# A change to a kernel

A Trainium2 kernel in raw Bass. Each change is traced through the code before it is run; then its result is given, and at the end why.

## The inputs

From the reference program:

~~~python
kernel_name = 'mk_gnn_preln_d2_gnn_r32_c69fe7'
~~~

The reference program's inputs, by name, type and shape:

~~~text
x: float32 [3125, 64]
src: int32 [103125]
dst: int32 [103125]
edge_weight: float32 [103125]
L0_gnn_W: float32 [64, 128]
L0_gnn_bn_gamma: float32 [64]
L0_gnn_bn_beta: float32 [64]
L0_gnn_bn_mean: float32 [64]
L0_gnn_bn_var: float32 [64]
L1_gnn_manifold_weights: float32 [11]
~~~

## The kernel

This version passes the check below. Parts that the changes do not touch are left out, as marked.

~~~python
from contextlib import ExitStack
import concourse.bass as bass
from concourse import mybir
F32 = mybir.dt.float32
F16 = mybir.dt.float16
I32 = mybir.dt.int32
I16 = mybir.dt.int16
ALU = mybir.AluOpType
ACT = mybir.ActivationFunctionType
AX = mybir.AxisListType
N = 3125
C = 64
P = 125
NJ = N // P
E = 103125
T = E // P
G = 11
SLOTS = 3
NG = T // G
BODY = NG // SLOTS
OH = 3
WIDE = 4
BUNDLES = [tuple(range(k, min(k + WIDE, G))) for k in range(0, G, WIDE)]
NB = len(BUNDLES)
PIECES = [(0, 6), (6, G)]
WINDOW = P
TROWS = T // G
Q_UP = 256.0
CHUNK = 500
BPC = CHUNK // P
CHUNKS = [(c * CHUNK, min(CHUNK, N - c * CHUNK)) for c in range(-(-N // CHUNK))]
NC = len(CHUNKS)
LAYERS = 10
UJ = 5
NQ = NJ // UJ
RESIDENT = (1, 4)
STREAMED = (NC - 1) * (NQ - len(RESIDENT))
RING = 3
LN_EPS = 1e-5
BN_EPS = 1e-5
NORM_EPS = 1e-8
W_UP = 512.0
RSQRT_MAGIC = float(0x5F3759DF)
A_HI = 2.0 ** -11
H_UP = 4096.0
UNSCALE = 1.0 / (W_UP * A_HI * H_UP)
def gnn_kernel(nc, x_d, src_d, dst_d, ew_d, w_d, gamma_d, beta_d, mean_d, var_d, mix_d, out_d):
    p_d = nc.dram_tensor("p_rows", (N, C), F32, kind="Internal").ap()
    q_d = nc.dram_tensor("q_rows", (N + 1, C), F32, kind="Internal").ap()
    q16_d = nc.dram_tensor("q_halves", (N, 2 * C), F16, kind="Internal").ap()
    key_d = nc.dram_tensor("key_rows", (T, P), F32, kind="Internal").ap()
    adj_d = nc.dram_tensor("adjacency", (N * N + WIDE * P, 1), F32, kind="Internal").ap()
    adj_rows = adj_d[0:N * N, :].rearrange("(j p d) o -> p j (d o)", p=P, d=N)
    split_d = nc.dram_tensor("split_units", (STREAMED, P, UJ * 2 * CHUNK), F16, kind="Internal").ap()
    ctx = ExitStack()
    with ctx:
        def sb(name, shape, dt):
            return ctx.enter_context(nc.sbuf_tensor(name, shape, dt))
        def sem(name):
            return ctx.enter_context(nc.semaphore(name))
        ps = [ctx.enter_context(nc.psum_tensor(f"bank{b}", [128, 512], F32)) for b in range(8)]
        z_acc = sb("z_acc", [P, NJ, C], F32)
        mix = sb("mix", [P, LAYERS + 1], F32)
        fold = sb("fold", [128, C], F32)
        hh_all = sb("hh_all", [P, 4, NJ, 2 * C], F16)
        hh = [[hh_all[:, 2 * a + s] for s in range(2)] for a in range(2)]
        stage0 = sb("stage0", [P, UJ * CHUNK], F32)
        UNIT = UJ * 2 * CHUNK
        LAST = NJ * 2 * P
        n_res = (NC - 1) * len(RESIDENT)
        ARENA = (n_res + RING) * UNIT + LAST
        arena = sb("arena", [P, ARENA], F16)
        res = [arena[:, k * UNIT:(k + 1) * UNIT].rearrange("p (j h d) -> p j h d", j=UJ, h=2) for k in range(n_res)]
        last_adj = arena[:, n_res * UNIT:n_res * UNIT + LAST].rearrange("p (j h d) -> p j h d", j=NJ, h=2)
        ring = [arena[:, n_res * UNIT + LAST + k * UNIT:n_res * UNIT + LAST + (k + 1) * UNIT]
                .rearrange("p (j h d) -> p j h d", j=UJ, h=2) for k in range(RING)]
        stage = [stage0[:, :]] + [arena[:, a0:a0 + UNIT].bitcast(F32)
                                  for a0 in (ARENA - UNIT, n_res * UNIT, (n_res - 1) * UNIT)]
        at = [0]
        def carve(shape, dt):
            n = 1
            for s in shape:
                n *= s
            halves = n if dt in (F16, I16) else 2 * n
            at[0] += at[0] % 2
            v = arena[:, at[0]:at[0] + halves]
            at[0] += halves
            assert at[0] <= ARENA
            v = v if dt == F16 else v.bitcast(dt)
            if len(shape) == 2:
                v = v.rearrange("p (a b) -> p a b", b=shape[1])
            return v
        src_f = carve([T], F32)
        dst_f = carve([T], F32)
        w_up = carve([T], F32)
        key_f = carve([T], F32)
        to_spare = carve([T], F32)
        in_window = carve([T], F32)
        cols = carve([T], F32)
        q_index = carve([T], I32)
        w16 = carve([T, 2], F16)
        window_node = carve([NG], F32)
        first_node = carve([NG], F32)
        first_i = carve([NG], I32)
        outside = carve([1], I32)
        inside = carve([1], F32)
        iota16 = carve([N + 1], I16)
        onehot = [carve([N + 1], F16) for _ in range(OH)]
        ident = carve([P], F32)
        ones = carve([P], F32)
        before = carve([WIDE, P], F16)
        iota_sq = carve([P], I32)
        spare_i = carve([1], I32)
        spare_f = carve([1], F32)
        row_f = carve([1], F32)
        rows_at = at[0]
        keyrow = [carve([G, P], F32) for _ in range(SLOTS)]
        dstrow = [carve([G, P], I32) for _ in range(SLOTS)]
        rows = [arena[:, rows_at + k * 2 * G * P:rows_at + (k + 1) * 2 * G * P].bitcast(F32)
                .rearrange("p (a b) -> p a b", b=P) for k in range(6)]
        src_row_i, dst_row_i, w_row, src_row, dst_row, key_row = rows
        src_row_i, dst_row_i = src_row_i.bitcast(I32), dst_row_i.bitcast(I32)
        pick_dst = [carve([G, P], F16) for _ in range(SLOTS)]
        REP = sum(len(b) * (len(b) + 1) // 2 * P for b in BUNDLES)
        repeat = carve([REP], F16)
        count = [carve([G], F32) for _ in range(SLOTS)]
        shift = carve([G], F32)
        src_x = [carve([G], I32) for _ in range(SLOTS)]
        q_x = carve([G], I32)
        adj_x = [carve([G], I32) for _ in range(SLOTS)]
        src_c = [carve([G], F32) for _ in range(SLOTS)]
        key_c = carve([G], F32)
        node_c = carve([1], F32)
        w16_c = [carve([G, 2], F16) for _ in range(SLOTS)]
        later = [carve([2 * G], F32) for _ in range(SLOTS)]
        w_sum = [carve([G], F32) for _ in range(SLOTS)]
        q_window = [carve([2 * C], F16) for _ in range(SLOTS)]
        gathers_at = at[0]
        p_g = [carve([G, C], F32) for _ in range(SLOTS)]
        msg = [carve([G, C], F32) for _ in range(SLOTS)]
        norm_s, norm_c = (hh_all[:, k].rearrange("p j c -> p (j c)").bitcast(F32).rearrange("p (j c) -> p j c", c=C)
                          for k in (2, 3))
        h0t = arena[:, gathers_at:gathers_at + 2 * N].bitcast(F32)
        assert at[0] >= gathers_at + 2 * N
        msg16 = [carve([G, 2 * C], F16) for _ in range(SLOTS)]
        zeros = carve([N], F32)
        zeros16 = carve([128 + CHUNK], F16)
        pq = hh_all[:, 0:2].rearrange("p a j c -> p (a j c)").bitcast(F32).rearrange("p (j c) -> p j c", c=2 * C)
        q16 = hh_all[:, 2]
        w_nat = carve([2 * C], F32)
        w_t = carve([2 * C], F32)
        w_fold = carve([2 * C], F32)
        bn = carve([4, C], F32)
        inv = carve([C], F32)
        bias = carve([C], F32)
        halves_sb = [sb(f"halves_sb{k}", [128, CHUNK], F32) for k in range(2)]
        stat = [sb(f"stat{k}", [P, NJ], F32) for k in range(4)]
        square = sb("square", [P, BPC * C], F32)
        h_new = sb("h_new", [P, BPC * C], F32)
        n_sq = [sb(f"n_sq{k}", [P, BPC], F32) for k in range(2)]
        n_eps = [sb(f"n_eps{k}", [P, BPC], F32) for k in range(2)]
        n_tanh = [sb(f"n_tanh{k}", [P, BPC], F32) for k in range(2)]
        factor = [sb(f"factor{k}", [P, BPC], F32) for k in range(2)]
        iota_fold = halves_sb[1][:, 0:C].bitcast(I32)
        fold_b = halves_sb[0][:, 0:C]
        edges_loaded, x_loaded, bn_loaded, mix_loaded, w_loaded = (
            sem(n) for n in ("edges_loaded", "x_loaded", "bn_loaded", "mix_loaded", "w_loaded"))
        iotas_ready, ident_ready, zeros_ready = sem("iotas_ready"), sem("ident_ready"), sem("zeros_ready")
        zero_filled = sem("zero_filled")
        key_ready, rows_turned, columns_copied, columns_ready, key_stored = (
            sem(n) for n in ("key_ready", "rows_turned", "columns_copied", "columns_ready", "key_stored"))
        firsts_ready, firsts_spread, inside_ready, inside_summed, windows_ready = (
            sem(n) for n in ("firsts_ready", "firsts_spread", "inside_ready", "inside_summed", "windows_ready"))
        window_made, window_out = sem("window_made"), sem("window_out")
        q_ready, q_step, q_landed = sem("q_ready"), sem("q_step"), sem("q_landed")
        h0_ready, h0_turned, h0t_copied = sem("h0_ready"), sem("h0_turned"), sem("h0t_copied")
        w_turned, w_folded, pq_made, pq_ready, pq_stored = (
            sem("w_turned"), sem("w_folded"), sem("pq_made"), sem("pq_ready"), sem("pq_stored"))
        dve_step = sem("dve_step")
        keyrow_loaded = [sem(f"keyrow_loaded{s}") for s in range(SLOTS)]
        gathered = [sem(f"gathered{s}") for s in range(SLOTS)]
        keyrow_free, bundles_begun, groups_begun, repeat_ready, repeat_out, prep_ready = (
            sem("keyrow_free"), sem("bundles_begun"), sem("groups_begun"), sem("repeat_ready"), sem("repeat_out"), sem("prep_ready"))
        scattered = sem("scattered")
        pre_ready, msg_hi_ready, msg_ready = sem("pre_ready"), sem("msg_hi_ready"), sem("msg_ready")
        msg_done = sem("msg_done")
        pq_copied = sem("pq_copied")
        onehot_ready, onehot_free = sem("onehot_ready"), sem("onehot_free")
        out0_ready, out0_copied, out0_turned, out0_added = (
            sem("out0_ready"), sem("out0_copied"), sem("out0_turned"), sem("out0_added"))
        h1_ready = sem("h1_ready")
        adj_loaded = [sem(f"adj_loaded{k}") for k in range(len(stage))]
        adj_hi_ready, adj_split, stage_free = sem("adj_hi_ready"), sem("adj_split"), sem("stage_free")
        unit_stored = [sem(f"unit_stored{k}") for k in range(2)]
        streamed = [sem(f"streamed{k}") for k in range(RING)]
        unit_used = sem("unit_used")
        product_ready, bank_free, turned, squared, eps_ready, tanh_ready, new_ready, hi_ready, hh_ready = (
            sem(n) for n in ("product_ready", "bank_free", "turned", "squared", "eps_ready", "tanh_ready",
                             "new_ready", "hi_ready", "hh_ready"))
        out_stored = sem("out_stored")
        block = ctx.enter_context(nc.Block())
        units = [(c, q) for c in range(NC - 1) for q in range(NQ)]
        streamed_of = {}
        resident_of = {}
        for c, q in units:
            if q in RESIDENT:
                resident_of[c, q] = len(resident_of)
            else:
                streamed_of[c, q] = len(streamed_of)
        SPLITS = [(c, q, UJ * q, UJ) for c, q in units] + [(NC - 1, 0, 0, 20), (NC - 1, 1, 20, 5)]
        STAGE = [k % len(stage) if k < len(SPLITS) - 4 else k % 2 for k in range(len(SPLITS))]
        def split_out(c, q):
            if c == NC - 1:
                return last_adj[:, 20 * q:20 + 5 * q]
            return res[resident_of[c, q]] if (c, q) in resident_of else ring[streamed_of[c, q] % 2]
        @block.sync
        def _(sp):
# ... lines 218 to 221 left out
            sp.dma_start(w_nat[0:C, :], w_d).then_inc(w_loaded, 16)
            for k, dram in enumerate((gamma_d, beta_d, mean_d, var_d)):
                sp.dma_start(bn[:, k, :], dram.partition_broadcast(P)).then_inc(bn_loaded, 16)
            sp.dma_start(mix[:], mix_d.partition_broadcast(P)).then_inc(mix_loaded, 16)
# ... lines 226 to 230 left out
            sp.wait_ge(zeros_ready, 1)
            sp.dma_start(q_d[N:N + 1, :], zeros[0:1, 0:C]).then_inc(pq_stored, 16)
            sp.dma_start(q16_d.rearrange("(j p) c -> p j c", p=P), q16).then_inc(pq_stored, 16)
            sp.wait_ge(pq_stored, 64)
# ... lines 235 to 237 left out
            key_flat = key_d.rearrange("t p -> (t p)")
            with sp.Fori(0, BODY) as i:
                for s in range(SLOTS):
                    g = i * SLOTS + s
                    node = sp.value_load(first_i[0:1, bass.ds(g, 1)], min_val=0, max_val=N - WINDOW)
                    sp.wait_ge(keyrow_free, g + 1)
                    for p0, p1 in PARTS:
                        sp.dma_start(keyrow[s][p0:p1].rearrange("p a b -> p (a b)"),
                                     key_flat[bass.ds(g * (G * P), G * P)].partition_broadcast(p1 - p0)
                                     ).then_inc(keyrow_loaded[s], 16)
                        sp.dma_start(dstrow[s][p0:p1].rearrange("p a b -> p (a b)"),
                                     dst_d[bass.ds(g * (G * P), G * P)].partition_broadcast(p1 - p0)
                                     ).then_inc(keyrow_loaded[s], 16)
                    sp.wait_ge(window_out, g * 2 + 2)
                    sp.dma_start(q_window[s][0:WINDOW, :], q16_d[bass.ds(node, WINDOW), :]).then_inc(keyrow_loaded[s], 16)
            sp.wait_ge(scattered, 16 * T + 16)
            for k, (c, q, j0, nj) in enumerate(SPLITS):
                d0, nd = CHUNKS[c]
                if k == 1:
                    sp.wait_ge(out0_ready, 1)
                if STAGE[k] in STAGE[:k]:
                    sp.wait_ge(stage_free, max(m for m in range(k) if STAGE[m] == STAGE[k]) + 1)
                for p0, p1 in PARTS:
                    sp.dma_start(stage[STAGE[k]][p0:p1, 0:nj * nd].rearrange("p (j d) -> p j d", d=nd),
                                 adj_rows[p0:p1, j0:j0 + nj, d0:d0 + nd]).then_inc(adj_loaded[STAGE[k]], 16)
            sp.wait_ge(unit_stored[0], 32 * (STREAMED - STREAMED // 2))
            sp.wait_ge(unit_stored[1], 32 * (STREAMED // 2))
            sp.wait_ge(stage_free, len(SPLITS))
            sp.wait_ge(unit_used, RING + STREAMED)
            def stream(i, r0):
                for v in range(STREAMED):
                    sp.wait_ge(unit_used, i * (2 * STREAMED) + (r0 * STREAMED + v + 1))
                    for p0, p1 in PARTS:
                        sp.dma_start(ring[v % RING][p0:p1].rearrange("p j h d -> p (j h d)"),
                                     split_d[v, p0:p1]).then_inc(streamed[v % RING], 16)
            stream(0, 1)
            with sp.Fori(0, LAYERS // 2 - 1) as i:
                stream(i, 2)
                stream(i, 3)
            sp.wait_ge(hh_ready, NC * (LAYERS + 1))
            sp.dma_start(out_d.rearrange("(j p) c -> p j c", p=P), z_acc[:]).then_inc(out_stored, 16)
            sp.wait_ge(out_stored, 16)
        @block.gpsimd
        def _(pool):
            nc.gpsimd.iota(iota16, pattern=[[1, N + 1]], base=0, channel_multiplier=0).then_inc(iotas_ready, 1)
            nc.gpsimd.iota(iota_sq, pattern=[[1, P]], base=0, channel_multiplier=-1).then_inc(iotas_ready, 1)
            nc.gpsimd.iota(spare_i, pattern=[[1, 1]], base=N * N, channel_multiplier=1).then_inc(iotas_ready, 1)
            nc.gpsimd.iota(iota_fold, pattern=[[1, C]], base=0, channel_multiplier=-1).then_inc(iotas_ready, 1)
            pool.sem_inc(bundles_begun, 2 * NB)
            pool.wait_ge(zeros_ready, 1)
            nc.gpsimd.dma_start(adj_d[N * N:N * N + WIDE * P, :].rearrange("(p a) o -> p (a o)", a=WIDE), zeros[:, 0:WIDE]
                                ).then_inc(scattered, 16)
            pool.wait_ge(pq_stored, 64)
            pool.wait_ge(windows_ready, 1)
            some_outside = pool.value_load(outside[0:1, 0:1], min_val=0, max_val=E)
            def group(i, s):
                pool.wait_ge(prep_ready, i * SLOTS + (s + 1))
                pool.sem_inc(groups_begun, 1)
                for bundle in BUNDLES:
                    for k in bundle:
                        nc.gpsimd.indirect_dma_start(
                            out=p_g[s][:, k, :], out_offset=None, in_=p_d,
                            in_offset=bass.IndirectOffsetOnAxis(ap=src_x[s][:, k:k + 1], axis=0)
                        ).then_inc(gathered[s], 16)
                    if bundle == BUNDLES[0]:
                        pool.wait_ge(zero_filled, 32 * NJ)
                    pool.wait_ge(scattered, i * (SLOTS * G * 16) + (s * G + bundle[0]) * 16 + 16)
                    pool.sem_inc(bundles_begun, 1)
                    for k in bundle:
                        nc.gpsimd.indirect_dma_start(
                            out=adj_d, out_offset=bass.IndirectOffsetOnAxis(ap=adj_x[s][:, k:k + 1], axis=0),
                            in_=w_sum[s][:, k:k + 1], in_offset=None, compute_op=ALU.add).then_inc(scattered, 16)
                g = i * SLOTS + s
                with pool.If(some_outside > 0):
                    nc.gpsimd.tensor_copy(q_x, q_index[:, bass.ds(g * G, G)]).then_inc(q_step, 1)
                    pool.wait_ge(q_step, g + 1)
                    pool.wait_ge(gathered[s], i * (16 * G) + 16 * G)
                    pool.sem_inc(groups_begun, 1)
                    for k in range(G):
                        nc.gpsimd.indirect_dma_start(
                            out=p_g[s][:, k, :], out_offset=None, in_=q_d,
                            in_offset=bass.IndirectOffsetOnAxis(ap=q_x[:, k:k + 1], axis=0),
                            compute_op=ALU.add).then_inc(q_landed, 16)
                    pool.wait_ge(q_landed, g * (16 * G) + 16 * G)
                pool.sem_inc(q_ready, 1)
            with nc.gpsimd.Fori(0, BODY) as i:
                for s in range(SLOTS):
                    group(i, s)
        @block.scalar
        def _(act):
            act.sem_inc(window_out, 2 * SLOTS)
            act.wait_ge(zeros_ready, 1)
            for j in range(NJ):
                if j == NJ // 2:
                    act.wait_ge(keyrow_loaded[1], 80)
                for p0, p1 in PARTS:
                    nc.scalar.dma_start(adj_rows[p0:p1, j, :], zeros[p0:p1]).then_inc(zero_filled, 16)
            def window_rows(g, s, piece):
                k0, k1 = PIECES[piece]
                act.wait_ge(window_made, g * 2 + (piece + 1))
                if piece == 0:
                    nc.scalar.activation(later[s], ps[7][0:P, REP_AT:REP_AT + 2 * G], ACT.Copy).then_inc(repeat_out, 1)
                nc.scalar.activation(msg[s][:, k0:k1, :],
                                     ps[7][0:P, 0:(k1 - k0) * C].rearrange("p (k c) -> p k c", c=C),
                                     ACT.Copy, scale=1.0 / Q_UP).then_inc(window_out, 1)
            def message(g, s):
                act.wait_ge(pre_ready, g + 1)
                nc.scalar.activation(msg[s], msg[s], ACT.Silu).then_inc(msg_done, 1)
                act.wait_ge(msg_done, g + 1)
                nc.scalar.activation(msg16[s][:, :, 0:C], msg[s], ACT.Copy).then_inc(msg_hi_ready, 1)
            for g in range(2):
                window_rows(g, g, 0)
                window_rows(g, g, 1)
            with nc.scalar.Fori(0, BODY - 1) as i:
                for s in range(SLOTS):
                    message(i * SLOTS + s, s)
                    window_rows(i * SLOTS + (s + 2), (s + 2) % SLOTS, 0)
                    window_rows(i * SLOTS + (s + 2), (s + 2) % SLOTS, 1)
            for s in range(SLOTS):
                g = (BODY - 1) * SLOTS + s
                message(g, s)
                if g + 2 < NG:
                    window_rows(g + 2, (s + 2) % SLOTS, 0)
                    window_rows(g + 2, (s + 2) % SLOTS, 1)
            act.wait_ge(out0_ready, 1)
            for c, (d0, nd) in enumerate(CHUNKS):
                if c >= 2:
                    act.wait_ge(out0_turned, c - 1)
                nc.scalar.activation(halves_sb[c % 2][:, 0:nd], ps[c][:, 0:nd], ACT.Copy).then_inc(out0_copied, 1)
            def high_half(k):
                c, q, j0, nj = SPLITS[k]
                nd = CHUNKS[c][1]
                act.wait_ge(adj_loaded[STAGE[k]], 32 * STAGE[:k + 1].count(STAGE[k]))
                if (c, q) in streamed_of and streamed_of[c, q] >= 2:
                    v = streamed_of[c, q]
                    act.wait_ge(unit_stored[v % 2], 32 * (v // 2))
                    act.wait_ge(unit_used, RING + v - 1)
                if k == len(SPLITS) - 3:
                    act.wait_ge(stage_free, k - 1)
                nc.scalar.activation(split_out(c, q)[:, :, 0, :],
                                     stage[STAGE[k]][:, 0:nj * nd].rearrange("p (j d) -> p j d", d=nd),
                                     ACT.Copy, scale=A_HI).then_inc(adj_hi_ready, 1)
            def store_unit(k):
                if SPLITS[k][:2] in streamed_of:
                    v = streamed_of[SPLITS[k][:2]]
                    act.wait_ge(adj_split, k + 1)
                    for p0, p1 in PARTS:
                        nc.scalar.dma_start(split_d[v, p0:p1],
                                            ring[v % 2][p0:p1].rearrange("p j h d -> p (j h d)")
                                            ).then_inc(unit_stored[v % 2], 16)
            high_half(0)
            high_half(1)
            act.wait_ge(h1_ready, 1)
            nc.scalar.activation(hh[0][0][:, :, 0:C], norm_c, ACT.Copy, scale=H_UP).then_inc(hi_ready, 1)
            act.wait_ge(hh_ready, NC)
            act.sem_inc(bank_free, NC)
            store_unit(0)
            def new_values(i, r0, c):
                d0, nd = CHUNKS[c]
                kk = r0 * NC + c
                k = i * (2 * NC) + kk
                b = kk % 2
                w = nd // P * C
                act.wait_ge(product_ready, k + 1)
                nc.scalar.activation(halves_sb[b][:, 0:nd], ps[ACC[c]][:, 0:nd], ACT.Copy,
                                     scale=UNSCALE).then_inc(bank_free, 1)
                act.wait_ge(turned, k + 1)
                nc.scalar.activation(square[:, 0:w], ps[TURN[c]][0:P, 0:w], ACT.Square).then_inc(squared, 1)
                act.wait_ge(eps_ready, k + 1)
                nc.scalar.activation(n_tanh[b][:, 0:nd // P], n_eps[b][:, 0:nd // P], ACT.Tanh).then_inc(tanh_ready, 1)
                act.wait_ge(new_ready, k + 1)
                nc.scalar.activation(hh[1 - r0 % 2][0][:, d0 // P:(d0 + nd) // P, 0:C],
                                     h_new[:, 0:w].rearrange("p (j c) -> p j c", c=C), ACT.Copy,
                                     scale=H_UP).then_inc(hi_ready, 1)
# ... lines 412 to 417 left out
            for c in range(NC):
                new_values(0, 1, c)
            with nc.scalar.Fori(0, LAYERS // 2 - 1) as i:
                for r0 in (2, 3):
                    for c in range(NC):
                        new_values(i, r0, c)
        @block.vector
        def _(dve):
            done = [0]
            def link(ins):
                done[0] += 1
                ins.then_inc(dve_step, 1)
                dve.wait_ge(dve_step, done[0])
            def rsqrt(did, y, t, v):
                yi = y.bitcast(I32)
                did(nc.vector.tensor_scalar(yi, v.bitcast(I32), 1, None, ALU.logical_shift_right))
                did(nc.vector.tensor_scalar(yi, yi, -1.0, RSQRT_MAGIC, ALU.mult, ALU.add))
                for _ in range(3):
                    did(nc.vector.scalar_tensor_tensor(out=t, in0=y, scalar=-0.5, in1=y, op0=ALU.mult, op1=ALU.mult))
                    did(nc.vector.tensor_tensor(t, t, v, ALU.mult))
                    did(nc.vector.scalar_tensor_tensor(out=y, in0=t, scalar=1.5, in1=y, op0=ALU.add, op1=ALU.mult))
            def layernorm_relu(x, out, sq):
                mean, var, neg, rstd = (s[:, :] for s in stat)
                wide = (lambda v: v.unsqueeze(2).to_broadcast([P, NJ, C]))
                link(nc.vector.tensor_reduce(out=mean, in_=x, axis=AX.X, op=ALU.add))
                link(nc.vector.tensor_scalar(neg, mean, -1.0 / C, None, ALU.mult))
                link(nc.vector.tensor_tensor(out, x, wide(neg), ALU.add))
                link(nc.vector.tensor_tensor(sq, out, out, ALU.mult))
                link(nc.vector.tensor_reduce(out=var, in_=sq, axis=AX.X, op=ALU.add))
                link(nc.vector.tensor_scalar(neg, var, 1.0 / C, LN_EPS, ALU.mult, ALU.add))
                rsqrt(link, rstd, mean, neg)
                link(nc.vector.tensor_tensor(sq, out, wide(rstd), ALU.mult))
                return nc.vector.tensor_scalar(out, sq, 0.0, None, ALU.max)
            dve.sem_inc(keyrow_free, SLOTS)
            dve.sem_inc(onehot_ready, 1)
            nc.vector.memset(zeros, 0.0).then_inc(zeros_ready, 1)
            nc.vector.memset(zeros16, 0.0).then_inc(zeros_ready, 1)
            dve.wait_ge(x_loaded, 16)
# ... lines 456 to 461 left out
            link(nc.vector.tensor_copy(spare_f, spare_i))
            nc.vector.tensor_scalar(row_f, spare_f, -float(N * N), None, ALU.add)
            nc.vector.tensor_scalar(fold_b, iota_fold, -float(C), None, ALU.is_equal)
            link(nc.vector.tensor_scalar(fold[:], iota_fold, 0.0, None, ALU.is_equal))
            link(nc.vector.tensor_tensor(fold[:], fold[:], fold_b, ALU.add))
# ... lines 467 to 470 left out
            link(nc.vector.scalar_tensor_tensor(
                out=key_row[0:TROWS].rearrange("q a p -> q (a p)"),
                in0=src_row[0:TROWS].rearrange("q a p -> q (a p)"), scalar=float(N),
                in1=dst_row[0:TROWS].rearrange("q a p -> q (a p)"), op0=ALU.mult, op1=ALU.add))
            dve.sem_inc(key_ready, 1)
            for n, column in enumerate((src_f, dst_f, w_up)):
                for half, (a0, a1) in enumerate(((0, 6), (6, G))):
                    dve.wait_ge(rows_turned, 2 * n + half + 1)
                    nc.vector.tensor_copy(column[:, a0 * TROWS:a1 * TROWS],
                                          ps[2 * (n % 2) + half][0:P, 0:(a1 - a0) * TROWS]
                                          ).then_inc(columns_copied, 1)
            dve.wait_ge(columns_copied, 6)
            link(nc.vector.scalar_tensor_tensor(out=key_f, in0=src_f, scalar=float(N), in1=dst_f,
                                                op0=ALU.mult, op1=ALU.add))
            dve.sem_inc(columns_ready, 1)
            link(nc.vector.tensor_scalar(w_up, w_up, W_UP, None, ALU.mult))
            link(nc.vector.tensor_copy(w16[:, :, 0], w_up))
            link(nc.vector.tensor_tensor(w16[:, :, 1], w_up, w16[:, :, 0], ALU.subtract))
            link(nc.vector.tensor_scalar(to_spare, key_f, -1.0, spare_f, ALU.mult, ALU.add))
            for n in range(1, WIDE):
                own = to_spare.rearrange("p (g k) -> p g k", k=G)[:, :, n:G:WIDE]
                last = nc.vector.tensor_scalar(own, own, float(n * P), None, ALU.add)
            link(last)
            dve.wait_ge(firsts_spread, 1)
            link(nc.vector.tensor_scalar(first_node, ps[4][0:P, 0:NG], float(N - WINDOW), None, ALU.min))
            nc.vector.tensor_copy(first_i, first_node)
            nc.vector.tensor_scalar(window_node, first_node, row_f, None, ALU.add)
            grouped = (lambda v: v.rearrange("p (g k) -> p g k", k=G))
            link(nc.vector.tensor_tensor(grouped(cols), grouped(dst_f),
                                         first_node.unsqueeze(2).to_broadcast([P, NG, G]), ALU.subtract))
            link(nc.vector.tensor_scalar(in_window, cols, 0.0, None, ALU.is_ge))
            link(nc.vector.scalar_tensor_tensor(out=in_window, in0=cols, scalar=float(WINDOW), in1=in_window,
                                                op0=ALU.is_lt, op1=ALU.mult))
            link(nc.vector.tensor_scalar(cols, dst_f, -1.0, float(N), ALU.mult, ALU.add))
            link(nc.vector.tensor_tensor(cols, cols, in_window, ALU.mult))
            link(nc.vector.tensor_tensor(q_index, cols, dst_f, ALU.add))
            link(nc.vector.tensor_reduce(out=inside, in_=in_window, axis=AX.X, op=ALU.add))
            dve.sem_inc(inside_ready, 1)
            dve.wait_ge(inside_summed, 1)
            link(nc.vector.tensor_scalar(outside, ps[5][0:P, 0:1], -1.0, float(E), ALU.mult, ALU.add))
            dve.sem_inc(windows_ready, 1)
            dve.wait_ge(bn_loaded, 64)
            link(nc.vector.tensor_scalar(bias, bn[:, 3, :], BN_EPS, None, ALU.add))
            rsqrt(link, inv, bn[:, 3, :], bias)
            link(nc.vector.tensor_tensor(inv, inv, bn[:, 0, :], ALU.mult))
            link(nc.vector.tensor_tensor(bias, inv, bn[:, 2, :], ALU.mult))
            link(nc.vector.tensor_tensor(bias, bn[:, 1, :], bias, ALU.subtract))
            dve.wait_ge(w_turned, 1)
            link(nc.vector.tensor_copy(w_t[0:C, :], ps[3][0:C, 0:2 * C]))
            link(nc.vector.tensor_tensor(w_t[0:C, 0:C], w_t[0:C, 0:C], w_t[0:C, C:2 * C], ALU.subtract))
            nc.vector.tensor_tensor(w_fold[0:C, 0:C], w_t[0:C, 0:C], inv[0:C], ALU.mult).then_inc(w_folded, 1)
            nc.vector.tensor_tensor(w_fold[0:C, C:2 * C], w_t[0:C, C:2 * C], inv[0:C], ALU.mult).then_inc(w_folded, 1)
            for c, (d0, nd) in enumerate(CHUNKS):
                dve.wait_ge(h0_turned, c + 1)
                nc.vector.tensor_copy(h0t[0:C, d0:d0 + nd], ps[4 + c % 2][0:C, 0:nd]).then_inc(h0t_copied, 1)
            for c, (d0, nd) in enumerate(CHUNKS):
                dve.wait_ge(pq_made, c + 1)
                nj = nd // P
                got = ps[6 + c % 2][0:P, 0:nj * 2 * C].rearrange("p (j c) -> p j c", c=2 * C)
                nc.vector.tensor_tensor(pq[:, d0 // P:d0 // P + nj, 0:C], got[:, :, 0:C],
                                        bias.unsqueeze(1).to_broadcast([P, nj, C]), ALU.add)
                link(nc.vector.tensor_copy(pq[:, d0 // P:d0 // P + nj, C:2 * C], got[:, :, C:2 * C]))
                dve.sem_inc(pq_copied, 1)
            link(nc.vector.tensor_scalar(q16[:, :, 0:C], pq[:, :, C:2 * C], Q_UP, None, ALU.mult))
            link(nc.vector.scalar_tensor_tensor(out=q16[:, :, C:2 * C], in0=pq[:, :, C:2 * C], scalar=Q_UP,
                                                in1=q16[:, :, 0:C], op0=ALU.mult, op1=ALU.subtract))
            dve.sem_inc(pq_ready, 1)
            base0 = done[0]
            def counted(step0, steps):
                step = [0]
                def did(ins):
                    step[0] += 1
                    assert step[0] <= steps
                    ins.then_inc(dve_step, 1)
                    dve.wait_ge(dve_step, step0 + step[0])
                return did
            def prep_columns(g, slot_turn, s, step0, used_before=True):
                did = counted(step0, 1)
                own = bass.ds(g * G, G)
                dve.wait_ge(bundles_begun, g * NB + 1)
                if used_before:
                    dve.wait_ge(onehot_ready, (g - 2) * G + 1)
                nc.vector.tensor_copy(w16_c[s], w16[:, own, :])
                nc.vector.tensor_copy(src_x[s], src_f[:, own])
                nc.vector.tensor_copy(src_c[s], src_f[:, own])
                nc.vector.tensor_copy(node_c, window_node[:, bass.ds(g, 1)])
                did(nc.vector.tensor_copy(key_c, key_f[:, own]))
                dve.wait_ge(keyrow_loaded[s], slot_turn * 80 + 80)
            def prep_repeats(s, tiles):
                at = 0
                for bundle in BUNDLES:
                    for n, k in enumerate(bundle):
                        w = (n + 1) * P
                        if k in tiles:
                            nc.vector.scalar_tensor_tensor(
                                out=repeat[:, at:at + w],
                                in0=keyrow[s][:, bundle[0]:k + 1, :].rearrange("p a b -> p (a b)"),
                                scalar=key_c[:, k:k + 1],
                                in1=before[:, WIDE - 1 - n:WIDE, :].rearrange("p a b -> p (a b)"),
                                op0=ALU.is_equal, op1=ALU.mult, accum_out=count[s][:, k:k + 1])
                        at += w
            def prep_window(s, step0):
                counted(step0 + 1, 1)(nc.vector.tensor_scalar(pick_dst[s], dstrow[s], node_c, None, ALU.is_equal))
                dve.sem_inc(keyrow_free, 1)
                dve.sem_inc(repeat_ready, 1)
            def prep_scatter(g, s, step0):
                did = counted(step0 + 2, 4)
                own = bass.ds(g * G, G)
                did(nc.vector.scalar_tensor_tensor(out=shift, in0=count[s], scalar=1.0, in1=to_spare[:, own],
                                                   op0=ALU.min, op1=ALU.mult))
                did(nc.vector.tensor_tensor(adj_x[s], shift, key_f[:, own], ALU.add))
                dve.wait_ge(repeat_out, g + 1)
                did(nc.vector.tensor_reduce(out=shift, in_=later[s].rearrange("p (k h) -> p k h", h=2), axis=AX.X, op=ALU.add))
                did(nc.vector.tensor_tensor(w_sum[s], w_up[:, own], shift, ALU.add))
                dve.sem_inc(prep_ready, 1)
            def onehot_rows(g, s, tiles):
                for k in tiles:
                    dve.wait_ge(onehot_free, g * G + (k + 1))
                    nc.vector.tensor_scalar(onehot[(s * G + k) % OH], iota16, src_c[s][:, k:k + 1], None,
                                            ALU.is_equal).then_inc(onehot_ready, 1)
# ... lines 591 to 610 left out
            S = 6
            for g in range(2):
# ... lines 613 to 615 left out
                prep_scatter(g, g, base0 + S * g)
            with nc.vector.Fori(0, BODY - 1) as i:
                for s in range(SLOTS):
                    use(i * SLOTS + s, i, s, (i * SLOTS + (s + 2), i + (s + 2) // SLOTS, (s + 2) % SLOTS,
                                              i * (S * SLOTS) + (base0 + S * (s + 2))))
            for s in range(SLOTS):
                g = (BODY - 1) * SLOTS + s
                use(g, g // SLOTS, s, (g + 2, (g + 2) // SLOTS, (s + 2) % SLOTS, base0 + S * (g + 2))
                    if g + 2 < NG else None)
            done[0] = base0 + S * NG
            for c, (d0, nd) in enumerate(CHUNKS):
                nj = nd // P
                v = z_acc[:, d0 // P:d0 // P + nj, :]
                dve.wait_ge(out0_turned, c + 1)
                nc.vector.tensor_tensor(v, v, ps[c][0:P, 0:nj * C].rearrange("p (j c) -> p j c", c=C),
                                        ALU.add).then_inc(out0_added, 1)
            dve.wait_ge(out0_added, NC)
# ... lines 633 to 642 left out
            def low_halves(c):
                for k, (cc, q, j0, nj) in enumerate(SPLITS):
                    if cc != c:
                        continue
                    nd = CHUNKS[c][1]
                    dve.wait_ge(adj_hi_ready, k + 1)
                    o = split_out(c, q)
                    nc.vector.scalar_tensor_tensor(out=o[:, :, 1, :], in0=o[:, :, 0, :], scalar=-1.0 / A_HI,
                                                   in1=stage[STAGE[k]][:, 0:nj * nd].rearrange("p (j d) -> p j d", d=nd),
                                                   op0=ALU.mult, op1=ALU.add).then_inc(adj_split, 1)
                    dve.wait_ge(adj_split, k + 1)
                    dve.sem_inc(stage_free, 1)
            base1 = done[0]
            STEPS = 17
            def new_values(i, r0, c):
                d0, nd = CHUNKS[c]
                kk = r0 * NC + c
                k = i * (2 * NC) + kk
                b = kk % 2
                nj = nd // P
                w = nj * C
                layer = i * 2 + (r0 + 1)
                step = [0]
                def did(ins):
                    step[0] += 1
                    ins.then_inc(dve_step, 1)
                    dve.wait_ge(dve_step, i * (2 * NC * STEPS) + (base1 + kk * STEPS + step[0]))
                new = h_new[:, 0:w].rearrange("p (j c) -> p j c", c=C)
                n_s, n_e, n_t, f = (v[b][:, 0:nj] for v in (n_sq, n_eps, n_tanh, factor))
                dve.wait_ge(squared, k + 1)
                did(nc.vector.tensor_reduce(out=n_s, in_=square[:, 0:w].rearrange("p (j c) -> p j c", c=C),
                                            axis=AX.X, op=ALU.add))
                rsqrt(did, f, n_e, n_s)
                did(nc.vector.tensor_tensor(n_t, f, n_s, ALU.mult))
# ... lines 677 to 681 left out
                nc.vector.tensor_tensor(new, ps[TURN[c]][0:P, 0:w].rearrange("p (j c) -> p j c", c=C),
                                        f.unsqueeze(2).to_broadcast([P, nj, C]), ALU.mult).then_inc(new_ready, 1)
                dve.wait_ge(new_ready, k + 1)
                zc = z_acc[:, d0 // P:d0 // P + nj, :]
                nc.vector.scalar_tensor_tensor(out=zc, in0=new, scalar=mix[:, bass.ds(layer, 1)], in1=zc,
                                               op0=ALU.mult, op1=ALU.add)
                dve.wait_ge(hi_ready, k + 2)
                own = hh[1 - r0 % 2][0][:, d0 // P:d0 // P + nj, :]
                did(nc.vector.scalar_tensor_tensor(out=own[:, :, C:2 * C], in0=new, scalar=H_UP,
                                                   in1=own[:, :, 0:C], op0=ALU.mult, op1=ALU.subtract))
                did(nc.vector.tensor_scalar(hh[1 - r0 % 2][1][:, d0 // P:d0 // P + nj, :], own, A_HI, None, ALU.mult))
                dve.sem_inc(hh_ready, 1)
                assert step[0] == STEPS
# ... lines 695 to 699 left out
            for c in range(NC):
                new_values(0, 1, c)
            with nc.vector.Fori(0, LAYERS // 2 - 1) as i:
                for r0 in (2, 3):
                    for c in range(NC):
                        new_values(i, r0, c)
        @block.tensor
        def _(pe):
            pe.wait_ge(ident_ready, 1)
            pe.wait_ge(key_ready, 1)
            for n, row in enumerate((src_row, dst_row, w_row)):
                for half, (a0, a1) in enumerate(((0, 6), (6, G))):
                    if n == 2:
# ... lines 713 to 764 left out
            def window_rows(g, s, piece):
                k0, k1 = PIECES[piece]
                for k in range(k0, k1):
                    for h in range(2):
                        last = nc.tensor.matmul(ps[7][0:P, (k - k0) * C:(k - k0 + 1) * C], pick_dst[s][0:WINDOW, k, :],
                                                q_window[s][0:WINDOW, h * C:(h + 1) * C], start=(h == 0), stop=(h == 1))
                last.then_inc(window_made, 1)
            def second_piece(g, s):
                pe.wait_ge(window_out, g * 2 + (1 + 2 * SLOTS))
                window_rows(g, s, 1)
            def add_messages(g, s, tiles):
                pe.wait_ge(msg_ready, g + 1)
                for k in tiles:
                    pe.wait_ge(onehot_ready, g * G + (k + 2))
                    for c, (d0, nd) in enumerate(CHUNKS):
                        last = nc.tensor.matmul(ps[c][:, 0:nd], msg16[s][:, k, :],
                                                onehot[(s * G + k) % OH][:, d0:d0 + nd], start=False, stop=False)
                    last.then_inc(onehot_free, 1)
            def group(g, s, ahead):
                n = (s + 2) % SLOTS
                add_messages(g, s, range(0, 7))
                if ahead:
                    pe.wait_ge(window_out, g * 2 + (4 + 2 * SLOTS))
                    sum_repeats(g + 2, n)
                    window_rows(g + 2, n, 0)
                add_messages(g, s, range(7, 9))
                if ahead:
                    second_piece(g + 2, n)
                add_messages(g, s, range(9, G))
# ... lines 794 to 816 left out
            def turn(c, k, b):
                pe.wait_ge(bank_free, k + (NC + 1))
                for u in range(CHUNKS[c][1] // P):
                    last = nc.tensor.matmul(ps[TURN[c]][0:P, u * C:(u + 1) * C], halves_sb[b][:, u * P:(u + 1) * P],
                                            fold[:], start=True, stop=True)
                last.then_inc(turned, 1)
            def multiply(i, r0):
                for c, (d0, nd) in enumerate(CHUNKS):
                    kk = r0 * NC + c
                    k = i * (2 * NC) + kk
                    pe.wait_ge(bank_free, k + (NC + 1 - (3 if 3 <= c < NC - 1 else 4 if c < 3 else NC)))
                    for j in range(NJ):
                        if c == 0 and j % BPC == 0:
# ... lines 830 to 858 left out
PARTS = ((0, 112), (112, P))
REP_AT = 400
ACC = [0, 1, 2, 0, 1, 2, 3]
TURN = [4, 5, 6, 4, 5, 6, 7]
_INS = ['x', 'src', 'dst', 'edge_weight', 'L0_gnn_W', 'L0_gnn_bn_gamma', 'L0_gnn_bn_beta', 'L0_gnn_bn_mean',
        'L0_gnn_bn_var', 'L1_gnn_manifold_weights']
def kernel(**inputs):
# ... lines 866 to 871 left out
    for name in _INS:
        a = _np.ascontiguousarray(inputs[name])
        arrays[f"in_{name}_dram"] = a
        args.append(nc.dram_tensor(f"in_{name}_dram", a.shape, _mybir.dt.from_np(a.dtype), kind="ExternalInput").ap())
    args.append(nc.dram_tensor("out_0_dram", (N, C), _mybir.dt.float32, kind="ExternalOutput").ap())
# ... lines 877 to 880 left out
~~~

## The check

Each version is built for the chip and then run in the instruction-level simulator with its race detector on. The run must end, and the outputs must be finite and agree with the reference within bounds. A version can fail by a data race, a semaphore race, a deadlock, NaN or inf, wrong values, a read of memory that it has not written, or a refusal by the build. The simulator fills memory that was never written with NaN and refuses most reads of bytes that still belong to an earlier tile.

## Change 1, to the kernel above

~~~diff
--- before.py
+++ after.py
@@ -104,6 +104,8 @@
         first_i = carve([NG], I32)
         outside = carve([1], I32)
         inside = carve([1], F32)
+        beyond = carve([1], I32)
+        last_first = carve([1], F32)
         iota16 = carve([N + 1], I16)
         onehot = [carve([N + 1], F16) for _ in range(OH)]
         ident = carve([P], F32)
@@ -166,7 +168,8 @@
         edges_loaded, x_loaded, bn_loaded, mix_loaded, w_loaded = (
             sem(n) for n in ("edges_loaded", "x_loaded", "bn_loaded", "mix_loaded", "w_loaded"))
         iotas_ready, ident_ready, zeros_ready = sem("iotas_ready"), sem("ident_ready"), sem("zeros_ready")
-        zero_filled = sem("zero_filled")
+        first_zeros, other_zeros = sem("first_zeros"), [sem(f"other_zeros{k}") for k in range(2)]
+        OTHERS = NQ * (NC - 2) + 1
         key_ready, rows_turned, columns_copied, columns_ready, key_stored = (
             sem(n) for n in ("key_ready", "rows_turned", "columns_copied", "columns_ready", "key_stored"))
         firsts_ready, firsts_spread, inside_ready, inside_summed, windows_ready = (
@@ -290,6 +293,11 @@
             pool.wait_ge(pq_stored, 64)
             pool.wait_ge(windows_ready, 1)
             some_outside = pool.value_load(outside[0:1, 0:1], min_val=0, max_val=E)
+            some_beyond = pool.value_load(beyond[0:1, 0:1], min_val=0, max_val=E + N)
+            pool.wait_ge(first_zeros, 32 * NQ)
+            with pool.If(some_beyond > 0):
+                pool.wait_ge(other_zeros[0], 32 * (OTHERS - OTHERS // 2))
+                pool.wait_ge(other_zeros[1], 32 * (OTHERS // 2))
             def group(i, s):
                 pool.wait_ge(prep_ready, i * SLOTS + (s + 1))
                 pool.sem_inc(groups_begun, 1)
@@ -299,8 +307,6 @@
                             out=p_g[s][:, k, :], out_offset=None, in_=p_d,
                             in_offset=bass.IndirectOffsetOnAxis(ap=src_x[s][:, k:k + 1], axis=0)
                         ).then_inc(gathered[s], 16)
-                    if bundle == BUNDLES[0]:
-                        pool.wait_ge(zero_filled, 32 * NJ)
                     pool.wait_ge(scattered, i * (SLOTS * G * 16) + (s * G + bundle[0]) * 16 + 16)
                     pool.sem_inc(bundles_begun, 1)
                     for k in bundle:
@@ -323,15 +329,24 @@
             with nc.gpsimd.Fori(0, BODY) as i:
                 for s in range(SLOTS):
                     group(i, s)
+                pool.wait_ge(other_zeros[0], 32 * (OTHERS - OTHERS // 2))
+                pool.wait_ge(other_zeros[1], 32 * (OTHERS // 2))
         @block.scalar
         def _(act):
             act.sem_inc(window_out, 2 * SLOTS)
             act.wait_ge(zeros_ready, 1)
-            for j in range(NJ):
-                if j == NJ // 2:
-                    act.wait_ge(keyrow_loaded[1], 80)
-                for p0, p1 in PARTS:
-                    nc.scalar.dma_start(adj_rows[p0:p1, j, :], zeros[p0:p1]).then_inc(zero_filled, 16)
+            for c, (d0, nd) in enumerate(CHUNKS):
+                for q in range(NQ if c < NC - 1 else 1):
+                    if (c, q) == (3, 0):
+                        act.wait_ge(keyrow_loaded[1], 80)
+                    n = NQ * (c - 1) + q
+                    if (c, q) > (3, 0):
+                        act.wait_ge(other_zeros[n % 2], 32 * (n // 2))
+                    j0, nj = (UJ * q, UJ) if c < NC - 1 else (0, NJ)
+                    for p0, p1 in PARTS:
+                        nc.scalar.dma_start(adj_rows[p0:p1, j0:j0 + nj, d0:d0 + nd],
+                                            zeros[p0:p1, 0:nj * nd].rearrange("p (j d) -> p j d", d=nd)
+                                            ).then_inc(first_zeros if c == 0 else other_zeros[n % 2], 16)
             def window_rows(g, s, piece):
                 k0, k1 = PIECES[piece]
                 act.wait_ge(window_made, g * 2 + (piece + 1))
@@ -508,6 +523,9 @@
             dve.sem_inc(inside_ready, 1)
             dve.wait_ge(inside_summed, 1)
             link(nc.vector.tensor_scalar(outside, ps[5][0:P, 0:1], -1.0, float(E), ALU.mult, ALU.add))
+            link(nc.vector.tensor_reduce(out=last_first, in_=first_node[:, 0:SLOTS], axis=AX.X, op=ALU.max))
+            link(nc.vector.tensor_scalar(last_first, last_first, -float(CHUNK - WINDOW), 0.0, ALU.add, ALU.max))
+            link(nc.vector.tensor_tensor(beyond, last_first, outside, ALU.add))
             dve.sem_inc(windows_ready, 1)
             dve.wait_ge(bn_loaded, 64)
             link(nc.vector.tensor_scalar(bias, bn[:, 3, :], BN_EPS, None, ALU.add))
~~~

### Trace

**Step 1. The hunks in order.**
- Arena carving adds `beyond` (I32) and `last_first` (F32). Every later carve moves up.
- Semaphores: `zero_filled` goes. `first_zeros` and two `other_zeros` arrive, with `OTHERS = NQ * (NC - 2) + 1`.
- Pool prologue: a second `value_load`, a wait on `first_zeros`, and a conditional wait on both `other_zeros`.
- Pool `group`: the wait on `zero_filled` before the first scatter is removed.
- Pool loop tail: both `other_zeros` waits, once per trip.
- Scalar queue: the zero fill of `adj_d` goes by column chunk rather than by row block.
- Vector: three linked instructions compute `beyond` before `windows_ready`.

**Step 2. Carve total and moved offsets.** In 2-byte units, `ARENA` is (12 + 3)·5000 + 6250 = 81250. The nine T-sized carves take 9·1650 = 14850. The three NG carves and two scalars reach 15304. The new pair adds 4, giving 15308. Then iota16 and three onehots reach 27812, and the small constants reach 29068 (`rows_at`). keyrow and dstrow reach 45568, pick_dst and repeat 52946, and the small slot buffers and q_window 53926. p_g and msg reach 62374, msg16 66598, zeros 72848, zeros16 73476, and the weights and bias 75012. The assertion holds with 6238 to spare.

Could the shift of 4 move a live buffer under a stage or resident unit? Units begin at multiples of 5000 up to 60000, the ring at 66250, and stage 1 at 76250. No carve edge crosses one of these: 66598 stays above 66250, and 75012 stays below 76250. All starts remain even, so the 32-bit views stay aligned.

**Step 3. Fill coverage.** N = 3125 gives NC = 7, six chunks of 500 and one of 125; NQ = 5.
- c = 0 issues five pairs, rows j 0–24, columns 0–499.
- c = 1..5 issue 25 pairs with n = 0..24.
- c = 6 issues one pair with n = 25, `(j0, nj) = (0, 25)`, columns 3000–3124.

Every element of N·N is written once. The source slice is 5·500 = 2500, or 25·125 = 3125, elements; `zeros` holds 3125, so the reads are in bounds and its memset precedes `zeros_ready`. The shapes [112 or 13, nj, nd] match on both sides. The largest DMA has 112·25 runs, far below the 65,535 descriptors per engine that the Trainium skill's DMA page gives as a limit for this issuing path.

**Step 4. Counts on `other_zeros`.** Does any wait pass on a mixture of increments? OTHERS = 26, 13 per parity, so the Pool waits are 32·13 = 416 on each: the whole total. On the scalar queue, (3,0) is n = 10, issued after the `keyrow_loaded[1]` wait.
- n = 11 waits for `other_zeros[1]` ≥ 160. The odd n issued are 1, 3, 5, 7, 9, which is 5·32 = 160.
- n = 12 waits for `other_zeros[0]` ≥ 192. The even n 0..10 give 6·32 = 192.
- n = 24 and n = 25 each wait for 384, and twelve pairs of that parity are out.

Every wait equals the full issued sum, so no partial increments of a later DMA can meet it. `first_zeros` ≥ 160 is likewise all five pairs. For c = 0 the negative n is never used as an index, since the conditional picks `first_zeros`.

**Step 5. Does the early wait close a cycle?** Pool needs `first_zeros`, and the scalar queue issues those right after `zeros_ready`, before any other wait. If `beyond` is positive, Pool needs every fill, and the fills need `keyrow_loaded[1]` ≥ 80. Those five DMAs belong to g = 1 on sync: `keyrow_free` ≥ 2 against the initial 3, `window_out` ≥ 4 against the initial 6, and `pq_stored` 64. No printed wait on that path needs a Pool group. Sync's few lines before the loop are left out. g = 3 needs `window_out` ≥ 8 for its last load, which the scalar engine gives only after the fills, so g = 4 cannot add to the awaited 80. No cycle shows.

**Step 6. Who computes `beyond`, and is it readable?** `first_node` is written and linked before the `cols` subtraction. The reduction takes [P, 3] to [P, 1]; then add −375 and max with 0; then an add with `outside` into I32. All are SBUF vector operations, and each is linked, so the next sees completed data. The F32/I32 mix goes through the fp32 datapath, and values stay below 2^24. `windows_ready` rises after the last link, and Pool waits for it before `value_load`. `base0 = done[0]` is taken later, so the three extra `dve_step` counts are absorbed.

**Step 7. Is the guard sufficient for the first trip?** Groups 0, 1, 2 scatter to `src*N + dst` or to a spare row at or above N·N. With `beyond` = 0, no edge is outside its window, so dst < first_node + 125, and every first_node is ≤ 375. Hence dst ≤ 499: exactly chunk 0, whose zeros were awaited. The spare rows are zeroed by Pool's own DMA, counted in `scattered`'s first 16, which precedes bundle 0. With `beyond` positive, Pool waits for all fills. In trip 0 the in-flight fills cover columns 500 and up, disjoint from the scatters. At trip 0's end both 416 waits run, so trips 1 to 24 scatter anywhere safely.

**Step 8. Does the removed wait still protect later reuse?** The arena holding `zeros` (66598–72848) is overwritten by ring units, and `adj_rows` is read by sync. Sync starts after `scattered` ≥ 16·T + 16. Pool issues the last scatters only after `first_zeros` and both totals, so that count implies all fills landed. The scalar write of ring 0 follows `adj_loaded`, which follows sync.

**Step 9. Could the overlap itself be reported?** The indirect scatter names all of `adj_d` as its output while fills of other columns are in flight on another queue. By address, the sets are disjoint (step 7). The kernel already runs up to four scatter-adds of one bundle at once into that same named output, which suggests that named elements rather than the whole tensor are compared. The Trainium skill does not say how a detector views it. This stays a residual doubt.

**Step 10. Weighing.** Coverage, counts, guard arithmetic, arena space and reuse all close. The riskiest new access is a group 0–2 scatter beside unfinished fills; `pool.wait_ge(first_zeros, 32 * NQ)` with the `some_beyond` branch closes it, and the loop-tail waits close later trips. The forecast is a pass, with a reported data race as the main alternative.

Verdict before the run: it passes the check (chance of passing: 80 in 100).

### Result

The version passed the check.

## Why change 1 passed

A near version failed with a semaphore race:

~~~text
SemaphoreRace: Activation (I-1045) waits for semaphore $109 other_zeros >= 352, which can be met by Activation (I-1019) (incremented it to 16), Activation (I-1020) (incremented it to 32), Activation (I-1021) (incremented it to 48), Activation (I-1022) (incremented it to 64), Activation (I-1023) (incremented it to 80), Activation (I-1024) (incremented it to 96), Activation (I-1025) (incremented it to 112), Activation (I-1026) (incremented it to 128), Activation (I-1027) (incremented it to 144), Activation (I-1028) (incremented it to 160), Activation (I-1029) (incremented it to 176), Activation (I-1030) (incremented it to 192), Activation (I-1031) (incremented it to 208), Activation (I-1032) ( [cut]
~~~

From that version to this one (the hunks that bear on the fault; 2 others are left out):

~~~diff
--- before.py
+++ after.py
@@ -169,6 +169,6 @@
             sem(n) for n in ("edges_loaded", "x_loaded", "bn_loaded", "mix_loaded", "w_loaded"))
         iotas_ready, ident_ready, zeros_ready = sem("iotas_ready"), sem("ident_ready"), sem("zeros_ready")
-        first_zeros, other_zeros = sem("first_zeros"), sem("other_zeros")
-        ALL_OTHER = 32 * (NQ * (NC - 2) + 1)
+        first_zeros, other_zeros = sem("first_zeros"), [sem(f"other_zeros{k}") for k in range(2)]
+        OTHERS = NQ * (NC - 2) + 1
         key_ready, rows_turned, columns_copied, columns_ready, key_stored = (
             sem(n) for n in ("key_ready", "rows_turned", "columns_copied", "columns_ready", "key_stored"))
@@ -338,11 +340,12 @@
                     if (c, q) == (3, 0):
                         act.wait_ge(keyrow_loaded[1], 80)
-                    if (c, q) > (3, 1):
-                        act.wait_ge(other_zeros, 32 * (NQ * (c - 1) + q - 1))
+                    n = NQ * (c - 1) + q
+                    if (c, q) > (3, 0):
+                        act.wait_ge(other_zeros[n % 2], 32 * (n // 2))
                     j0, nj = (UJ * q, UJ) if c < NC - 1 else (0, NJ)
                     for p0, p1 in PARTS:
                         nc.scalar.dma_start(adj_rows[p0:p1, j0:j0 + nj, d0:d0 + nd],
                                             zeros[p0:p1, 0:nj * nd].rearrange("p (j d) -> p j d", d=nd)
-                                            ).then_inc(first_zeros if c == 0 else other_zeros, 16)
+                                            ).then_inc(first_zeros if c == 0 else other_zeros[n % 2], 16)
             def window_rows(g, s, piece):
                 k0, k1 = PIECES[piece]
~~~

Two things could break. First, groups 0 to 2 scatter while fills still run. `first_zeros` covers chunk 0, columns 0 to 499. `beyond` stays zero only when no edge is outside its window and all three first nodes are at most 375, so dst is at most 499. Otherwise Pool waits for every fill, and the loop tail does so before trip 1.

Second, the throttle on the scalar queue. In the near version, with one `other_zeros`, the wait `32 * (NQ * (c - 1) + q - 1)` is first met at (3,2) and asks 352 when 12 pairs, 384, are issued. Increments of the twelfth pair can fill the count in place of an earlier one. The message names that wait, `other_zeros >= 352`; its list of increments is cut. The printed part of the message gives no rule; the Trainium skill's DMA page does: DMAs in flight that share a semaphore can satisfy a wait before an earlier one lands.

Here `other_zeros[n % 2]` with `32 * (n // 2)` asks for everything issued on that parity: 160 at n = 11, 192 at n = 12, 384 at n = 24 and 25. The other parity's pair may stay in flight. In the near version `ALL_OTHER` is 32 · 26 = 832, the whole sum; the Pool lines of that version are not printed, but if they wait for it, the early wait itself only limited the pairs in flight; its effect on a chip is not run.

The trace in hindsight. The forecast was right. Step 4 decided it: each parity wait equals the full sum issued on that semaphore. Step 7 closed the early scatters. Recounted: arena end 75012 of 81250, 26 pairs outside chunk 0, 13 per parity, 416 each. Step 9 rested on a guess about how the detector views the indirect scatter beside fills of other columns; the pass settles that for this checker and run. Step 5 left part of sync's lines unseen, and the pass shows that no deadlock arose there.

To carry over. When a DMA queue is throttled by waiting for all but its latest transfers, check that the wait equals everything issued on that semaphore so far, or that each increment it leaves out is ordered after those it counts; alternating semaphores keep the newer transfers out of the count.
